# A change to a kernel

A Trainium2 kernel in raw Bass. Each change is traced through the code before it is run; then its result is given, and at the end why.

## The inputs

The reference program's inputs, by name, type and shape:

~~~text
x: float32 [6250, 256]
src: int32 [106250]
dst: int32 [106250]
L0_gnn_W1: float32 [256, 256]
L0_gnn_b1: float32 [256]
L0_gnn_W2: float32 [256, 256]
L0_gnn_b2: float32 [256]
L0_mix_Wq: float32 [256, 256]
L0_mix_Wkv: float32 [512, 256]
L0_mix_Wproj: float32 [256, 256]
L0_mix_bproj: float32 [256]
L0_ffn_router_w: float32 [32, 256]
L0_ffn_router_b: float32 [32]
L0_ffn_W1: float32 [32, 256, 64]
L0_ffn_b1: float32 [32, 64]
L0_ffn_W2: float32 [32, 64, 256]
L0_ffn_b2: float32 [32, 256]
~~~

## The kernel

This version passes the check below. Parts that the changes do not touch are left out, as marked.

~~~python
from contextlib import ExitStack
import concourse.bass as bass
from concourse import mybir
ALU = mybir.AluOpType
ACT = mybir.ActivationFunctionType
F32 = mybir.dt.float32
I32 = mybir.dt.int32
U32 = mybir.dt.uint32
N, D = 6250, 256
NB, NS = 125, 50
E = 106250
GC = 18
NG = 49
GE = 128 * GC
EC = NG * GC
FC = 16
FG = 52
FE = 128 * FC
EF = FG * FC
ROW = 10
ER = E // 128
NR = ER // ROW
NR2 = NR + 1
CUTS = (0, 4, 12, NG)
LATE = 5
AT_ONCE = 16
BY_STEP = 5
PEEL = 16
NI = NS // 2
NW = NI * GC
QP = (NG + 1) // 2
RING = 8
TAIL = QP % RING
DH = 32
NE, H = 32, 64
YW = 2 * D + 2
W1_AT = -(-NE * (D + 1) // YW)
FIRST = 14080
FREE = FIRST // YW
PG = 80
CH = PG // 2
XR = D + 4
C_MEAN, C_VAR, C_RSTD, C_ID = D, D + 1, D + 2, D + 3
C_EXP = C_VAR
NOBODY = 1 << 20
XB = 8
WL = 7
BEHIND = 4288
AHEAD = 1
EARLY = 6
G = NS // 2
PASS = 5
UN = 8
EPS = 1e-5
BF16 = mybir.dt.bfloat16
F32R = mybir.dt.float32r
def wait(eng, sem, value):
    if isinstance(value, int) and value <= 0:
        return
    eng.wait_ge(sem, value)
def run(eng, n, stages, peel=4):
    run_mixed(eng, [(lag, n, work) for lag, work in stages], peel)
def run_mixed(eng, stages, peel, once={}):
    turns = (min(lag + n for lag, n, _ in stages) - peel) // 2
    def static(step):
        for lag, n, work in stages:
            if 0 <= step - lag < n:
                work(step - lag, (step - lag) % 2)
        if step in once:
            once[step]()
    assert all(not peel <= step < peel + 2 * turns for step in once)
    assert peel >= max(lag for lag, _, _ in stages) + 2
    for step in range(peel):
        static(step)
    with eng.Fori(0, turns) as i:
        for u in range(peel, peel + 2):
            for lag, n, work in stages:
                work(i * 2 + (u - lag), (u - lag) % 2)
    for step in range(peel + 2 * turns, max(lag + n for lag, n, _ in stages)):
        static(step)
def of_pair(work):
    def both(s, par):
        if par:
            work(s)
    return both
def run8(eng, n, stages):
    lag = max(l for l, _ in stages)
    def static(step):
        for l, work in stages:
            if 0 <= step - l < n:
                work(step - l, (step - l) % XB, (step - l) // XB)
# ... lines 92 to 99 left out
def ring(q):
    return q % RING if q < QP - TAIL else RING + q - (QP - TAIL)
def place_of(q):
    return 2 if q == QP - 1 else q % 2
def of_step(q):
    return range(min(2, NG - 2 * q))
def gps_layer(nc, x, src, dst, pairs, wkv, wyz, wq, wproj, bias3, rw, rb, w1, w2, out):
    y_table = nc.dram_tensor("y_table", [N, 2 * D], F32).ap()
    tokens_in = nc.dram_tensor("tokens_in", [PG * 128, XR], F32).ap()
    with ExitStack() as ctx:
        def sb(name, shape, dt=F32):
            return ctx.enter_context(nc.sbuf_tensor(name, shape, dt))
        def sem(name):
            return ctx.enter_context(nc.semaphore(name))
        ps = ctx.enter_context(nc.psum_tensor("ps", [128, 8, 512], F32))
        x_sb = sb("x_sb", [NB, NS, XR])
        routed = sb("routed", [128, 2, NI, NG])
        ident = sb("ident", [128, 128])
# ... lines 118 to 127 left out
        def rt(name, shape, dt=F32):
            return routing.enter_context(nc.sbuf_tensor(name, shape, dt))[:]
# ... lines 130 to 142 left out
        before = rt("before", [128, 128], BF16)
# ... lines 144 to 178 left out
        def pb(name, shape, dt=F32):
            return phase.enter_context(nc.sbuf_tensor(name, shape, dt))[:]
        prep = ExitStack()
        def prep_buffer(name, dt=F32):
            return prep.enter_context(nc.sbuf_tensor(name, [128, EC], dt))
        dst_rows = prep.enter_context(nc.sbuf_tensor("dst_rows", [128, ER], I32))
        row_i = prep.enter_context(nc.sbuf_tensor("row_i", [128, NR], I32))
        below = prep.enter_context(nc.sbuf_tensor("below", [128, NG * NR2], BF16))[:].rearrange("p (w k) -> p w k", w=NG)
        prep.enter_context(nc.sbuf_tensor("first_queries", [128, 512], F32))
        ends = prep.enter_context(nc.sbuf_tensor("ends", [128, 2 * EC], I32))[:].rearrange("p (e k) -> p e k", k=2)
# ... lines 189 to 192 left out
        w_raw = prep.enter_context(nc.sbuf_tensor("w_raw", [128, 2, 2, 2 * D], F32))
        wq_raw = prep.enter_context(nc.sbuf_tensor("wq_raw", [128, 2, D], F32))
# ... lines 195 to 204 left out
        wkv_h, wkv_l, wyz_h, wyz_l = (first.enter_context(nc.sbuf_tensor(n, [128, 2, 2 * D], F32R))[:]
                                      for n in ("wkv_h", "wkv_l", "wyz_h", "wyz_l"))
        wq_h, wq_l = (first.enter_context(nc.sbuf_tensor(n, [128, 2, D], F32R))[:] for n in ("wq_h", "wq_l"))
# ... lines 208 to 268 left out
        phase.close()
        s_in, s_w, s_id, s_c = sem("s_in"), sem("s_w"), sem("s_id"), sem("s_c")
        v_bias, v_st, v_ag, v_rs, a_xn = sem("v_bias"), sem("v_st"), sem("v_ag"), sem("v_rs"), sem("a_xn")
        p_b, pe_tr, pe_kv, pe_yz = sem("p_b"), sem("pe_tr"), sem("pe_kv"), sem("pe_yz")
        a_kx, p_kf, a_v, a_y, v_base, pe_cx = (sem(n) for n in (
            "a_kx", "p_kf", "a_v", "a_y", "v_base", "pe_cx"))
        v_cx, v_bd, pe_ct, v_ct, pe_m, v_m = (sem(n) for n in (
            "v_cx", "v_bd", "pe_ct", "v_ct", "pe_m", "v_m"))
        pe_q, a_ql, a_qp, a_qx, p_qf, pe_ks, v_ks, v_pr, v_rd = (sem(n) for n in (
            "pe_q", "a_ql", "a_qp", "a_qx", "p_qf", "pe_ks", "v_ks", "v_pr", "v_rd"))
        v_mx, v_rc, v_qs, pe_qt, a_qt, pe_at, v_at, a_nm, a_less, s_in0 = (sem(n) for n in (
            "v_mx", "v_rc", "v_qs", "pe_qt", "a_qt", "pe_at", "v_at", "a_nm", "a_less", "s_in0"))
        s_e, p_ix, v_sub, v_oh, pe_e, v_agg = (sem(n) for n in (
            "s_e", "p_ix", "v_sub", "v_oh", "pe_e", "v_agg"))
        g_in = [sem(f"g_in{k}") for k in range(UN)]
        p_ve, a_kp = sem("p_ve"), sem("a_kp")
        s_rt, s_ew, f_st, f_ag, f_mean, f_rs, f_xf, f_tr, f_xt, f_lg, f_lb = (sem(n) for n in (
            "s_rt", "s_ew", "f_st", "f_ag", "f_mean", "f_rs", "f_xf", "f_tr", "f_xt", "f_lg", "f_lb"))
        z_out, f_top, f_oe, pe_rank, f_pg, f_up, f_slot, p_eid, v_tok = (sem(n) for n in (
            "z_out", "f_top", "f_oe", "pe_rank", "f_pg", "f_up", "f_slot", "p_eid", "v_tok"))
        p_k, p_w, sc_out, f_nx, pe_xs, a_xs, a_wx, pe_hid, v_hid, pe_ys, v_ys = (sem(n) for n in (
            "p_k", "p_w", "sc_out", "f_nx", "pe_xs", "a_xs", "a_wx", "pe_hid", "v_hid", "pe_ys", "v_ys"))
        xs_in = [sem(f"xs_in{k}") for k in range(XB)]
        o_out = [sem(f"o_out{k}") for k in range(XB)]
        alone_a, alone_v, alone_gp = sem("alone_a"), sem("alone_v"), sem("alone_gp")
        r_ld, r_pad, r_v, pe_rows, r_fit, pe_fit = (sem(n) for n in (
            "r_ld", "r_pad", "r_v", "pe_rows", "r_fit", "pe_fit"))
        r_rows, r_start = sem("r_rows"), sem("r_start")
        r_win = [sem(f"r_win{k}") for k in range(3)]
        r_oh, r_pre, pe_rk, r_prod, r_r, r_ohr, v_val, pe_rt, a_rv, r_ready = (sem(n) for n in (
            "r_oh", "r_pre", "pe_rk", "r_prod", "r_r", "r_ohr", "v_val", "pe_rt", "a_rv", "r_ready"))
        a_hi, v_lo, v_o, pe_a, a_cn, pe_d, v_cm, v_cr, v_ev, x1_ready = (sem(n) for n in (
            "a_hi", "v_lo", "v_o", "pe_a", "a_cn", "pe_d", "v_cm", "v_cr", "v_ev", "x1_ready"))
        v_cols = sem("v_cols")
        p_one, b_rc, b_x1, q_c = sem("p_one"), sem("b_rc"), sem("b_x1"), sem("q_c")
        s_wr, a_wh, p_wl, v_xl, a_rl, a_xh, r_prep = (sem(n) for n in (
            "s_wr", "a_wh", "p_wl", "v_xl", "a_rl", "a_xh", "r_prep"))
        y_out = [sem(f"y_out{k}") for k in range(2)]
        w_in = g_in + [sem(f"w_in{k}") for k in range(-(-NG // WL) - UN)]
        x_v = x.rearrange("(b s) d -> b s d", s=NS)
        y_v = y_table.rearrange("(b s) d -> b s d", s=NS)
        in_v = tokens_in.rearrange("(t p) d -> p t d", p=128)
        BANK = (0, 1, 7)
        HALVES = ((0, 112), (112, NB))
        block = ctx.enter_context(nc.Block())
        def load_edges(eng, t_src, t_dst, done):
            last = E - (FG - 1) * FE
            rows = last // FC
            for t, w in ((t_src, src), (t_dst, dst)):
                eng.dma_start(t[:, 0:(FG - 1) * FC].rearrange("p (g c) -> p g c", c=FC),
                              w[0:(FG - 1) * FE].rearrange("(g p c) -> p g c", p=128, c=FC)).then_inc(done, 16)
                eng.dma_start(t[0:rows, (FG - 1) * FC:EF],
                              w[(FG - 1) * FE:(FG - 1) * FE + rows * FC].rearrange("(p c) -> p c", c=FC)).then_inc(done, 16)
                eng.dma_start(t[rows:rows + 1, (FG - 1) * FC:(FG - 1) * FC + last - rows * FC],
                              w[(FG - 1) * FE + rows * FC:E].rearrange("(p c) -> p c", p=1)).then_inc(done, 16)
        @block.sync
        def _(sp):
            def load_window(w, begin):
                sp.dma_start(ends[:, w * GC:(w + 1) * GC], pairs[bass.ds(begin, GE), :].rearrange("(p c) k -> p c k", c=GC)
                             ).then_inc(r_win[sum(w >= c for c in CUTS[1:])], 16)
            sp.dma_start(dst_rows[:], dst[0:128 * ER].rearrange("(p c) -> p c", c=ER)).then_inc(r_ld, 16)
            for a, b in HALVES:
                sp.dma_start(x_sb[a:b, 0:EARLY, 0:D], x_v[a:b, 0:EARLY]).then_inc(s_in0, 16)
            load_window(0, 0)
            sp.wait_ge(r_start, 1)
            def load_windows(w0, w1):
                for w in range(w0, w1):
                    load_window(w, sp.value_load(starts[0:1, w:w + 1], min_val=0, max_val=E - GE))
            def load_rest():
                sp.dma_start(bias_sb[:], bias3.rearrange("a d -> () a d").to_broadcast([128, 3, D])).then_inc(s_w, 16)
                sp.dma_start(wp_sb[:], wproj.rearrange("(c p) o -> p c o", p=128)).then_inc(s_w, 16)
                sp.dma_start(rw_sb[:], rw.rearrange("(c p) o -> p c o", p=128)).then_inc(s_rt, 16)
                sp.dma_start(rb_sb[:], rb.rearrange("n -> () n").to_broadcast([128, NE])).then_inc(s_rt, 16)
            load_windows(1, AT_ONCE)
            def store_y(s, par):
                sp.wait_ge(a_hi, s + 1)
                sp.wait_ge(v_lo, s + 1)
                sp.dma_start(y_v[:, bass.ds(s, 1), :], yt[:, par:par + 1, :].bitcast(F32)).then_inc(y_out[par], 16)
            def more_windows(k):
                return lambda: load_windows(AT_ONCE + k * BY_STEP, min(AT_ONCE + (k + 1) * BY_STEP, NG))
            turns = -(-(NG - AT_ONCE) // BY_STEP)
            run_mixed(sp, [(0, NS, store_y)], turns + 1, {**{k: more_windows(k) for k in range(turns)}, turns: load_rest})
            for k in range(2):
                sp.wait_ge(y_out[k], 16 * NS // 2)
# ... lines 353 to 358 left out
                sp.wait_ge(pe_d, (NI - 1) * QP + (W1_AT + 1) // 2)
            with sp.If(fast == 0):
                sp.wait_ge(x1_ready, 1)
            sp.dma_start(w2_sb, w2).then_inc(s_ew, 16)
            with sp.If(fast == 1):
                sp.wait_ge(pe_d, (NI - 1) * QP + (W1_AT * YW + 2 * NE * H) // (2 * YW) + 1)
            sp.dma_start(w1_sb, w1).then_inc(s_ew, 16)
            def load(c, k, r):
                wait(sp, o_out[k], r * 32)
                sp.dma_start(xs[:, k], in_v[:, bass.ds(c * 2, 2)]).then_inc(xs_in[k], 16)
            sp.wait_ge(sc_out, 16 * NS)
            run8(sp, CH, [(0, load)])
            for k in range(XB):
                sp.wait_ge(o_out[k], 32 * (CH // XB))
        @block.gpsimd
        def _(gp):
            gp.memset(row_w[:], 1000.0).then_inc(r_pad, 1)
            gp.iota(iota_w[:], [[1, NG], [0, 2]], base=0, channel_multiplier=0, allow_small_or_imprecise_dtypes=True).then_inc(r_pad, 1)
            gp.memset(ones_f[:], 1.0).then_inc(r_pad, 1)
            gp.memset(ident[:], 0.0).then_inc(q_c, 1)
            gp.memset(ident_b[:], 0.0).then_inc(q_c, 1)
            gp.memset(before[:], 1.0).then_inc(q_c, 1)
            gp.memset(restart[:], 1.0).then_inc(q_c, 1)
            gp.memset(mhalf[:], -0.5).then_inc(q_c, 1)
            gp.memset(nobody[:], 0.0).then_inc(q_c, 1)
            for a, b in HALVES:
                gp.dma_start(x_sb[a:b, EARLY:NS, 0:D], x_v[a:b, EARLY:NS]).then_inc(s_in, 16)
            gp.wait_ge(q_c, 6)
            for m in (ident, ident_b):
                gp.affine_select(out=m[:], in_=m[:], compare_op=ALU.not_equal, fill=1.0, base=0,
                                 pattern=[[-1, 128]], channel_multiplier=1).then_inc(q_c, 1)
            gp.affine_select(out=before[:], in_=before[:], compare_op=ALU.is_gt, fill=0.0, base=0,
                             pattern=[[1, 128]], channel_multiplier=-1).then_inc(q_c, 1)
            gp.memset(restart[:].rearrange("p (i c) -> p i c", c=GC)[:, :, 0:1], 0.0).then_inc(q_c, 1)
            for t, pattern, base, mult in ((iota_b, [[1, 256]], 1, 0), (iota_r, [[1, 128], [0, 2]], 0, 0),
                                           (iota_i, [[1, NI], [0, GC]], -NI, 0), (base_f, [[128, NG]], -1, 0)):
                gp.iota(t[:], pattern, base=base, channel_multiplier=mult, allow_small_or_imprecise_dtypes=True).then_inc(q_c, 1)
            gp.memset(nobody[:, C_ID:C_ID + 1].bitcast(I32), NOBODY).then_inc(q_c, 1)
            gp.iota(x_sb[:, :, C_ID:C_ID + 1].bitcast(I32), [[1, NS], [0, 1]], base=0, channel_multiplier=NS).then_inc(q_c, 1)
            gp.memset(hm0[:], 1.0).then_inc(s_id, 1)
            gp.memset(vv[:], 1.0).then_inc(s_id, 1)
            gp.wait_ge(s_id, 2)
            gp.affine_select(out=hm0[:].rearrange("p (a b) -> p a b", b=DH), in_=hm0[:].rearrange("p (a b) -> p a b", b=DH),
                             compare_op=ALU.is_ge, fill=0.0, base=0,
                             pattern=[[-DH, 128 // DH], [0, DH]], channel_multiplier=1).then_inc(s_id, 1)
            gp.wait_ge(s_id, 3)
            gp.affine_select(out=hmask[:].rearrange("p (a b) -> p a b", b=DH), in_=hm0[:].rearrange("p (a b) -> p a b", b=DH),
                             compare_op=ALU.is_ge, fill=0.0, base=DH - 1,
                             pattern=[[DH, 128 // DH], [0, DH]], channel_multiplier=-1).then_inc(s_id, 1)
            def root1(s):
                gp.wait_ge(v_ag, s + 1)
                wait(gp, v_rs, s - 1)
                gp.sem_inc(alone_gp, 1)
                gp.tensor_scalar(ve[:], mv[:, :, 1:2].rearrange("p t a -> p (t a)"), EPS, None, ALU.add).then_inc(p_ve, 2)
                gp.wait_ge(p_ve, s + 1)
                wait(gp, a_xn, s - 1)
                gp.tensor_tensor(rs[:], ve[:], mhalf[0:NB].to_broadcast([NB, 2]), ALU.pow).then_inc(v_rs, 2)
            def add_root(s, par):
                gp.wait_ge(a_y, s + 1)
                gp.wait_ge(a_xn, s + 1)
                gp.tensor_tensor(x_sb[:, s, 0:D], x_sb[:, s, 0:D], z[:, par], ALU.add).then_inc(v_base, 1)
            def add_keys(s, par):
                gp.wait_ge(a_kp, s + 1)
                gp.wait_ge(a_kx, s + 1)
                gp.tensor_tensor(kf[:, par], kf[:, par], kx[:, par], ALU.add).then_inc(p_kf, 1)
            def add_exponents(s, par):
                gp.wait_ge(a_qx, s + 1)
                gp.wait_ge(a_qp, s + 1)
                gp.tensor_tensor(qf_all[:, s, :], qf_all[:, s, :], qx[:, par], ALU.add).then_inc(p_qf, 1)
            def low_weights():
                for k, (h, l, w) in enumerate(((wkv_h, wkv_l, w_raw[:, 0]), (wyz_h, wyz_l, w_raw[:, 1]), (wq_h, wq_l, wq_raw[:]))):
                    gp.wait_ge(a_wh, k + 1)
                    gp.tensor_tensor(l, w, h.bitcast(F32), ALU.subtract).then_inc(p_wl, 1)
            low_weights()
            run_mixed(gp, [(AHEAD, NS, of_pair(root1)), (AHEAD + 4, NS, add_keys), (AHEAD + 4, NS, add_root), (AHEAD + 4, NS, add_exponents)], PEEL)
            gp.wait_ge(s_w, 32)
            gp.tensor_tensor(biast, bias_sb[:, 0], bias_sb[:, 1], ALU.add).then_inc(v_bias, 1)
            gp.wait_ge(v_bias, 1)
            gp.tensor_tensor(bias[:], biast, bias_sb[:, 2], ALU.add).then_inc(v_bias, 1)
            gp.wait_ge(v_bias, 2)
            for k in range(2):
                gp.wait_ge(y_out[k], 16 * NS // 2)
            gp.wait_ge(r_fit, 1)
            def windows(k):
                a, b = k * WL, min(k * WL + WL, NG)
                whole = min(b, N // 128)
                gp.dma_start(yy[:, a:whole, 0:2 * D], y_table[a * 128:whole * 128].rearrange("(w p) d -> p w d", p=128)).then_inc(w_in[k], 16)
                if b > whole:
                    gp.dma_start(yy[0:N - whole * 128, whole, 0:2 * D], y_table[whole * 128:N]).then_inc(w_in[k], 16)
            gp.wait_ge(v_base, NS)
            gp.wait_ge(pe_cx, NS)
            gp.wait_ge(p_qf, NS)
            gp.wait_ge(a_rv, NG)
            fast = gp.value_load(fits[0:1, 0:1], min_val=0, max_val=1)
            with gp.If(fast == 1):
                gp.memset(yy[:, 0:FREE, 2 * D:YW].bitcast(F32), 1.0).then_inc(p_one, 1)
                for k in range(-(-NG // WL)):
                    b = min(k * WL + WL, NG)
                    wait(gp, v_qs, min(-(-(b * YW - FIRST) // (2 * D)), G))
                    if b == NG:
                        gp.memset(yy[:, NG - 1, :].bitcast(F32), 0.0).then_inc(p_one, 1)
# ... lines 460 to 462 left out
            def add_bias(g):
                pair = x_sb[:, g * 2:g * 2 + 2, 0:D]
                gp.tensor_tensor(pair, pair, bias[0:NB].rearrange("p (a d) -> p a d", a=1).to_broadcast([NB, 2, D]), ALU.add).then_inc(p_b, 1)
            gp.wait_ge(v_at, G)
# ... lines 467 to 475 left out
            with gp.If(fast == 0):
# ... lines 477 to 501 left out
                STEPS = EF // UN
# ... lines 503 to 508 left out
            def root(g):
                for t in range(2):
                    s = g * 2 + t
                    gp.wait_ge(f_mean, g + 1)
                    gp.sem_inc(alone_gp, 1)
                    gp.tensor_scalar(fve[:, t:t + 1], x_sb[:, s, C_VAR:C_VAR + 1], EPS, None, ALU.add).then_inc(p_ve, 1)
                    gp.wait_ge(p_ve, s + 1 + NS)
                    gp.tensor_tensor(x_sb[:, s, C_RSTD:C_RSTD + 1], fve[:, t:t + 1], mhalf[0:NB], ALU.pow).then_inc(f_rs, 1)
            def expert_ids(g):
                gp.wait_ge(f_top, g * 4 + 4)
                gp.tensor_scalar(x_sb[:, g * 2:g * 2 + 2, C_EXP].bitcast(I32), best, -1.0, float(NE), ALU.mult, ALU.add).then_inc(p_eid, 1)
            def send(g):
                gp.wait_ge(f_slot, g + 1)
                gp.wait_ge(p_eid, g + 1)
                gp.wait_ge(f_rs, g * 2 + 2)
                for s in range(g * 2, g * 2 + 2):
                    gp.sem_inc(alone_gp, 1)
                    gp.indirect_dma_start(tokens_in, bass.IndirectOffsetOnAxis(ap=slot_u[:, s:s + 1], axis=0), x_sb[:, s, :], None).then_inc(sc_out, 16)
            gp.wait_ge(z_out, 32)
            for g in range(G):
# ... lines 529 to 539 left out
            def put(c, k, r):
                gp.wait_ge(v_ys, c + 1)
                for t in range(2):
                    gp.sem_inc(alone_gp, 1)
                    gp.indirect_dma_start(out, bass.IndirectOffsetOnAxis(ap=xs[:, k, t, C_ID:C_ID + 1].bitcast(U32), axis=0),
                                          ys[:, k, t, :], None, bounds_check=N - 1, oob_is_err=False).then_inc(o_out[k], 16)
            run8(gp, CH, [(0, put)])
        @block.scalar
        def _(act):
            def store_slots(g, par):
                act.wait_ge(pe_rt, g + 1)
                act.copy(routed[:, :, :, bass.ds(g, 1)].rearrange("p k i a -> p k (i a)"),
                         ps[:, 7, 0:2 * NI].rearrange("p (k i) -> p k i", k=2)).then_inc(a_rv, 1)
            def less_mean(s):
                act.wait_ge(v_ag, s + 1)
                wait(act, a_nm, s - 1)
                act.activation(less[:], mv[:, :, 0:1].rearrange("p t a -> p (t a)"), ACT.Copy, scale=-1.0).then_inc(a_less, 2)
            def norm(s):
                act.wait_ge(v_rs, s + 1)
                act.wait_ge(a_less, s + 1)
                wait(act, a_xn, s - 1)
                for t in range(2):
                    act.activation(nm[:, t:t + 1], less[:, t:t + 1], ACT.Copy, scale=rs[:, t:t + 1]).then_inc(a_nm, 1)
                wait(act, pe_tr, s - 1)
                act.wait_ge(a_nm, s + 1)
                for t in range(2):
                    act.activation(xn[:, t], x_sb[:, s - 1 + t, 0:D], ACT.Identity, bias=nm[:, t:t + 1], scale=rs[:, t:t + 1]).then_inc(a_xn, 1)
            def xt_high(s, par):
                act.wait_ge(pe_tr, s + 1)
                wait(act, pe_yz, s - 1)
                act.copy(xt_h[:, par], ps[:, 0, 0:250].rearrange("p (c n) -> p c n", c=2)).then_inc(a_xh, 1)
            def kv_act(s, par):
# ... lines 572 to 580 left out
                act.activation(qx[:, par], ps[0:NB, 0, 256:512], ACT.Relu, scale=-1.0).then_inc(a_ql, 1)
                if isinstance(s, int) and s == 0:
                    act.wait_ge(r_prep, 1)
                    act.wait_ge(p_wl, 3)
                if isinstance(s, int) and s == 11:
                    act.wait_ge(r_prep, 2)
                act.activation(qf_all[:, s, :], ps[0:NB, 0, 256:512], ACT.Relu).then_inc(a_qp, 1)
# ... lines 588 to 591 left out
                act.wait_ge(pe_yz, s + 1)
                if isinstance(s, int):
                    wait(act, y_out[par], s // 2 * 16)
                else:
# ... lines 596 to 605 left out
            act.wait_ge(s_id, 4)
            run_mixed(act, [(AHEAD + 1, NS, of_pair(norm)), (LATE + 2, NG, store_slots), (AHEAD + 3, NS, kv_act), (AHEAD + 2, NS, xt_high),
                            (AHEAD, NS, of_pair(less_mean))], PEEL)
            def keep_turned(g, par):
                act.wait_ge(pe_qt, g + 1)
                wait(act, pe_at, g - 1)
                act.copy(qsT[:, par].rearrange("p c n -> p (c n)"), ps[:, 2 + par, 0:500]).then_inc(a_qt, 1)
# ... lines 613 to 615 left out
            def counts(n, par):
                act.wait_ge(pe_a, n + 1)
                wait(act, pe_d, n - 1)
                act.copy(cnt_T[par][:].rearrange("p t h n -> p (t h n)"), ps[:, BANK[par], 0:(256 if par == 2 else 512)]).then_inc(a_cn, 1)
            def tokens(g):
                act.wait_ge(f_tr, g + 1)
                wait(act, f_lg, g)
                act.copy(xfT.rearrange("p c n -> p (c n)"), ps[:, 4, 0:500]).then_inc(f_xt, 1)
# ... lines 624 to 626 left out
                def block_counts(i):
                    for q in range(QP):
                        counts(i * QP + q, place_of(q))
                        if q == 15:
                            tokens(i - 1)
# ... lines 632 to 639 left out
            def pick(c, k, r):
                act.wait_ge(xs_in[k], r * 16 + 16)
                wait(act, pe_ys, c - 3)
                act.sem_inc(alone_a, 1)
                for t in range(2):
                    e = act.value_load(xs[0:1, k, t, C_EXP:C_EXP + 1].bitcast(I32), min_val=0, max_val=NE - 1)
                    act.copy(w1_x[:, k % 4 * 2 + t], w1_sb[:, :, bass.ds(e, 1), :].rearrange("p c e h -> p c (e h)"))
                    act.copy(w2_x[:, k % 4 * 2 + t], w2_sb[:, bass.ds(e, 1), :].rearrange("p e d -> p (e d)")).then_inc(a_wx, 1)
            def turned(c, k, r):
                act.wait_ge(pe_xs, c + 1)
                wait(act, pe_hid, c - 1)
                act.copy(xsT[:, k % 2].rearrange("p t c n -> p (t c n)"), ps[:, k % 2, :]).then_inc(a_xs, 1)
# ... lines 652 to 655 left out
        def _(pe):
            def fit():
                pe.wait_ge(r_ready, 1)
                pe.matmul(ps[0:1, 5, 0:2], ones_f[:, 0:1], good[:, 0:2], start=True, stop=True).then_inc(pe_fit, 1)
# ... lines 660 to 663 left out
            def ranks(g, par):
                pe.wait_ge(r_pre, g + 1)
                wait(pe, r_prod, g)
                total = pre[par][:].rearrange("p (i c) -> p i c", c=GC)[:, :, GC - 1:GC].to_broadcast([128, NI, GC])
                pe.matmul(ps[:, 1, 0:NW], before[:], total, start=True, stop=False)
                pe.matmul(ps[:, 1, 0:NW], ident_b[:], pre[par][:], start=False, stop=True).then_inc(pe_rk, 1)
            def route(g, par):
                pe.wait_ge(r_ohr, g + 1)
                pe.wait_ge(v_val, g + 1)
                wait(pe, a_rv, g)
                for c in range(GC):
                    mm = pe.matmul(ps[:, 7, 0:2 * NI], ohr[par][:, c // 2, :, c % 2], vals[par][:, :, :, c].rearrange("p k i -> p (k i)"),
                                   start=(c == 0), stop=(c == GC - 1))
                mm.then_inc(pe_rt, 1)
            def tr(s, par):
                pe.wait_ge(a_xn, s + 1)
                wait(pe, v_xl, s)
                wait(pe, a_qp, s)
                for c in range(2):
                    mm = pe.transpose(ps[:, 0, c * NB:(c + 1) * NB], xn[:, par, c * 128:(c + 1) * 128], ident[0:NB, 0:NB])
                mm.then_inc(pe_tr, 1)
            def project(out, par, w_h, w_l):
                for n, (t, w) in enumerate(((xt_h, w_h), (xt_h, w_l), (xt_l, w_h))):
                    for c in range(2):
                        mm = pe.matmul(out, t[:, par, c, :], w[:, c, :], start=(n == 0 and c == 0), stop=(n == 2 and c == 1))
                return mm
            def kvyz(s, par):
                pe.wait_ge(a_xh, s + 1)
                pe.wait_ge(v_xl, s + 1)
                if isinstance(s, int) and s == 0:
                    pe.wait_ge(p_wl, 3)
                wait(pe, a_kp, s - 1)
# ... lines 696 to 702 left out
            def context(s, par):
                pe.wait_ge(p_kf, s + 1)
                pe.wait_ge(a_v, s + 1)
                if isinstance(s, int) and s == 0:
                    pe.wait_ge(s_id, 4)
                for c in range(2):
                    mm = pe.matmul(ps[:, 6, c * 129:(c + 1) * 129], kf[:, par, c * 128:(c + 1) * 128], vv[:, par, c * 129:(c + 1) * 129],
                                   start=(isinstance(s, int) and s == 0 and c == 0), stop=(isinstance(s, int) and s == NS - 1),
                                   skip_group_check=True)
                mm.then_inc(pe_cx, 1)
            run_mixed(pe, [(LATE + 2, NG, route), (AHEAD + 5, NS, context), (AHEAD + 3, NS, kvyz), (AHEAD + 2, NS, tr), (LATE, NG, ranks)],
                      PEEL)
            pe.wait_ge(s_w, 32)
            pe.wait_ge(v_cx, 2)
# ... lines 717 to 728 left out
            def turn_queries(g, par):
                pe.wait_ge(v_qs, g + 1)
                wait(pe, a_qt, g - 1)
                for c in range(2):
                    for t in range(2):
                        mm = pe.transpose(ps[:, 2 + par, c * 250 + t * NB:c * 250 + (t + 1) * NB], qs[:, par, t, c * 128:(c + 1) * 128],
                                          ident[0:NB, 0:NB])
                mm.then_inc(pe_qt, 1)
            def att(g, par):
                pe.wait_ge(a_qt, g + 1)
                wait(pe, v_at, g - 1)
                if isinstance(g, int) and g == 0:
                    pe.wait_ge(v_m, 1)
                for t in range(2):
                    for c in range(2):
                        mm = pe.matmul(ps[0:NB, 6 + par, t * 256:(t + 1) * 256],
                                       qsT[:, par, c, t * NB:(t + 1) * NB], msb[:, c, :],
                                       start=(c == 0), stop=(c == 1))
                mm.then_inc(pe_at, 1)
# ... lines 748 to 750 left out
            def count(n, q):
                pe.wait_ge(v_o, n + 1)
                wait(pe, a_cn, n - 1)
                buf = ring(q)
                for t in of_step(q):
                    mm = pe.matmul(ps[:, BANK[place_of(q)], t * 256:(t + 1) * 256], oht[:, buf, t, :], ohs[:, buf, t, :], start=True, stop=True)
                mm.then_inc(pe_a, 1)
            def add_up(n, q, first, last):
                pe.wait_ge(a_cn, n + 1)
                for t in of_step(q):
                    g = q * 2 + t
                    for h in range(2):
                        w = cnt_T[place_of(q)][:, t, h, 0:NB + 1]
                        pe.matmul(ps[0:NB + 1, 2 + h, 0:D + 2], w, yy[:, g, D:YW], start=(first and t == 0), stop=False)
                        mm = pe.matmul(ps[0:NB + 1, 2 + h, 0:D], w, yy[:, g, 0:D], start=False, stop=(last and g == NG - 1))
                mm.then_inc(pe_d, 1)
            def turn(g):
                pe.wait_ge(f_xf, g * 2 + 2)
                wait(pe, f_xt, g)
                for c in range(2):
                    for t in range(2):
                        mm = pe.transpose(ps[:, 4, c * 250 + t * NB:c * 250 + (t + 1) * NB], fxf[:, t, c * 128:(c + 1) * 128],
                                          ident[0:NB, 0:NB])
                mm.then_inc(f_tr, 1)
            def logits(g):
                pe.wait_ge(f_xt, g + 1)
                wait(pe, f_lb, g)
                for t in range(2):
                    for c in range(2):
                        mm = pe.matmul(ps[0:NB, 5, t * NE:(t + 1) * NE], xfT[:, c, t * NB:(t + 1) * NB], rw_sb[:, c, :],
                                       start=(c == 0), stop=(c == 1))
                mm.then_inc(f_lg, 1)
            def ranks(g):
                pe.wait_ge(f_oe, g + 1)
                wait(pe, f_pg, g * 6)
                pe.matmul(ps[0:NB, 6, 0:2 * NE], earlier[0:NB, 0:NB], oe.rearrange("p t e -> p (t e)"), start=True, stop=False)
                pe.matmul(ps[0:NB, 6, NE:2 * NE], ones_b[0:NB, 0:NB], oe[:, 0], start=False, stop=True)
                for t in range(2):
                    mm = pe.matmul(ps[0:NB, 6, 2 * NE:3 * NE], ones_b[0:NB, 0:NB], oe[:, t], start=(t == 0), stop=(t == 1))
                mm.then_inc(pe_rank, 1)
            def block_sums(i, windows, older):
                n0 = i * QP
                def ready(q):
                    if windows:
                        for k in range(2 * q // WL, min(2 * q + 1, NG - 1) // WL + 1):
                            pe.wait_ge(w_in[k], 32 if k == (NG - 1) // WL else 16)
                        if q == 0:
                            pe.wait_ge(p_one, 1)
                        if q == FREE // 2:
                            pe.wait_ge(p_one, 3)
                for q in range(QP):
                    count(n0 + q, q)
                    if q == 1 and not windows:
                        if older:
                            logits(i - 2)
# ... lines 806 to 809 left out
                    if not windows:
                        if q == 10 and older:
                            ranks(i - 2)
                        if q == 14:
# ... lines 814 to 828 left out
            def edges(it, first, last):
                for k in range(UN):
                    pe.wait_ge(g_in[k], it * 16 + 16)
                    pe.wait_ge(v_oh, it * UN + k + 1)
                    for c in range(PASS):
                        pe.matmul(ps[0:NB, c, 0:D + 1], oneh[:, k % 2, c * NB:(c + 1) * NB], grow[:, k, D:2 * D + 1],
                                  start=(first and k == 0), stop=False, skip_group_check=True)
                        mm = pe.matmul(ps[0:NB, c, 0:D], oneh[:, k % 2, c * NB:(c + 1) * NB], grow[:, k, 0:D],
                                       start=False, stop=(last and k == UN - 1), skip_group_check=True)
                    mm.then_inc(pe_e, 1)
            STEPS = EF // UN
            with pe.If(fast == 0):
                pe.wait_ge(s_c, 4)
                def one_pass(r):
                    wait(pe, v_agg, r)
                    edges(r * STEPS, True, False)
                    with pe.Fori(1, STEPS - 1) as j:
                        edges(r * STEPS + j, False, False)
                    edges(r * STEPS + (STEPS - 1), False, True)
# ... lines 848 to 859 left out
            def turn_sorted(c, k, r):
                pe.wait_ge(f_nx, c * 2 + 2)
                wait(pe, a_xs, c - 1)
                for t in range(2):
                    for h in range(2):
                        mm = pe.transpose(ps[:, k % 2, (t * 2 + h) * 128:(t * 2 + h + 1) * 128], xsn[:, k % 2, t, h * 128:(h + 1) * 128], ident[:])
                mm.then_inc(pe_xs, 1)
            def hidden(c, k, r):
                pe.wait_ge(a_xs, c + 1)
                pe.wait_ge(a_wx, c * 2 + 2)
                wait(pe, v_hid, (c - 1) * 2)
                for t in range(2):
                    for h in range(2):
                        mm = pe.matmul(ps[0:H, 2 + k % 2, t * 128:(t + 1) * 128], w1_x[:, k % 4 * 2 + t, h, :], xsT[:, k % 2, t, h, :],
                                       start=(h == 0), stop=(h == 1))
                mm.then_inc(pe_hid, 1)
            def outputs(c, k, r):
                pe.wait_ge(v_hid, c * 2 + 2)
                wait(pe, v_ys, c - 1)
                for t in range(2):
                    mm = pe.matmul(ps[:, 4 + k % 2, t * D:(t + 1) * D], hT[:, k % 2, t, :], w2_x[:, k % 4 * 2 + t, 0:D], start=True, stop=True)
                mm.then_inc(pe_ys, 1)
# ... lines 882 to 884 left out
        def _(v):
            steps = [0]
            def then(ins):
                steps[0] += 1
                ins.then_inc(r_v, 1)
                v.wait_ge(r_v, steps[0])
# ... lines 891 to 907 left out
            def prepare(part):
                w0, w1 = CUTS[part], CUTS[part + 1]
                a, b = w0 * GC, w1 * GC
                v.wait_ge(r_win[part], 16 * (w1 - w0))
                then(v.tensor_scalar(nb_i[:, a:b], src_i[:, a:b], (NS + 1) / 2, 1.0 / NS, ALU.add, ALU.mult))
                then(v.scalar_tensor_tensor(tile_f[:, a:b], nb_i[:, a:b], -float(NS), src_i[:, a:b], ALU.mult, ALU.add))
# ... lines 914 to 922 left out
            def first_part():
                v.wait_ge(q_c, 15)
                prepare(0)
            def second_part():
                prepare(1)
            def third_part():
                prepare(2)
                v.sem_inc(r_prep, 1)
            def checks():
                then(v.tensor_reduce(good[:, 1:2], valid[:], mybir.AxisListType.X, ALU.add))
                v.wait_ge(r_r, NG)
                then(v.tensor_reduce(top[:, 0:1], rank[:], mybir.AxisListType.X, ALU.max))
                v.tensor_scalar(good[:, 0:1], top[:, 0:1], 127.0, None, ALU.is_le).then_inc(r_ready, 1)
            def fit():
                v.wait_ge(pe_fit, 1)
                then(v.tensor_scalar(top[0:1, 1:2], ps[0:1, 5, 0:1], 128.0, None, ALU.is_equal))
                then(v.tensor_scalar(top[0:1, 2:3], ps[0:1, 5, 1:2], float(E), None, ALU.is_equal))
                v.tensor_tensor(fits[:], top[0:1, 1:2], top[0:1, 2:3], ALU.mult).then_inc(r_fit, 1)
            def hot_block(g, par):
                wait(v, r_prod, g - 1)
                col = blk[:, bass.ds(g * GC, GC)].rearrange("p (a c) -> p a c", a=1).to_broadcast([128, NI, GC])
                v.tensor_tensor(ohI[par].rearrange("p (i c) -> p i c", c=GC), col, iota_i.rearrange("p (i c) -> p i c", c=GC),
                                ALU.is_equal).then_inc(r_oh, 1)
            def count_own(g, par):
                v.wait_ge(r_oh, g + 1)
                wait(v, pe_rk, g - 1)
                v.sem_inc(alone_v, 1)
                v.tensor_tensor_scan(pre[par], restart, ohI[par], 0.0, ALU.mult, ALU.add).then_inc(r_pre, 1)
            def values(g, par):
                v.wait_ge(r_oh, g + 1)
                wait(v, pe_rt, g - 1)
                over_k = [128, 2, NI, GC]
                col = vds[:, :, bass.ds(g * GC, GC)].rearrange("p k (a c) -> p k a c", a=1).to_broadcast(over_k)
                own = ohI[par].rearrange("p (k i c) -> p k i c", k=1, c=GC).to_broadcast(over_k)
                v.tensor_tensor(vals[par], own, col, ALU.mult).then_inc(v_val, 1)
            def pick_rank(g, par):
                v.wait_ge(pe_rk, g + 1)
                wait(v, r_r, g - 1)
                v.scalar_tensor_tensor(prod[par], ps[:, 1, 0:NW], -1.0, ohI[par], ALU.add, ALU.mult).then_inc(r_prod, 1)
            def sum_rank(g, par):
                v.wait_ge(r_prod, g + 1)
                with nc.allow_low_precision(reason="one term is not zero, and ranks up to 256 are exact"):
                    v.tensor_reduce(rank[:, bass.ds(g * GC, GC)], prod[par].rearrange("p (i c) -> p c i", c=GC),
                                    mybir.AxisListType.X, ALU.add).then_inc(r_r, 1)
            def hot_rank(g, par):
                v.wait_ge(r_r, g + 1)
                wait(v, pe_rt, g - 1)
                over_c = [128, GC // 2, 128, 2]
                col = rank[:, bass.ds(g * GC, GC)].rearrange("p (c a b) -> p c a b", a=1, b=2).to_broadcast(over_c)
                slots = iota_r.rearrange("p (a r b) -> p a r b", a=1, b=2).to_broadcast(over_c)
                v.tensor_tensor(ohr[par], col, slots, ALU.is_equal).then_inc(r_ohr, 1)
            def stats1(s, par):
                if isinstance(s, int) and s == 0:
                    v.wait_ge(s_in0, 32)
                if isinstance(s, int) and s == EARLY:
                    v.wait_ge(s_in, 32)
                v.sem_inc(alone_v, 1)
                v.bn_stats(st[:, par], x_sb[:, s, 0:D]).then_inc(v_st, 1)
            def stats2(s, par):
                v.wait_ge(v_st, s + 1)
                wait(v, p_ve, s - 1)
                wait(v, a_less, s - 1)
                v.sem_inc(alone_v, 1)
                v.bn_aggr(mv[:, par], st[:, par]).then_inc(v_ag, 1)
            def xt_low(s, par):
                v.wait_ge(a_xh, s + 1)
                wait(v, pe_yz, s - 1)
                v.tensor_tensor(xt_l[:, par], ps[:, 0, 0:250].rearrange("p (c n) -> p c n", c=2), xt_h[:, par].bitcast(F32),
                                ALU.subtract).then_inc(v_xl, 1)
            def low(s, par):
                v.wait_ge(a_hi, s + 1)
                v.wait_ge(a_y, s + 1)
                v.tensor_tensor(yt[:, par, 0:D], ps[0:NB, 4 + par, 0:D], yt[:, par, D:2 * D].bitcast(F32), ALU.subtract).then_inc(v_lo, 1)
            run_mixed(v, [(AHEAD, NS, stats1), (LATE + 1, NG, pick_rank), (AHEAD, NS, stats2),
                          (AHEAD + 3, NS, xt_low), (LATE, NG, hot_block), (LATE + 1, NG, sum_rank), (LATE, NG, count_own), (LATE, NG, values), (LATE + 1, NG, hot_rank), (AHEAD + 4, NS, low)],
                      PEEL, {LATE - 1: first_part, LATE + 2: second_part, LATE + 9: third_part})
            v.wait_ge(pe_cx, NS)
            v.wait_ge(s_id, 4)
            for c in range(2):
                v.tensor_copy(cx[:, c], ps[:, 6, c * 129:(c + 1) * 129]).then_inc(v_cx, 1)
            v.wait_ge(v_cx, 2)
            for c in range(2):
                v.tensor_tensor(cbd[:, c], cx[:, c, 0:128], hmask[:], ALU.mult).then_inc(v_bd, 1)
# ... lines 1006 to 1016 left out
            def keep_merged():
                v.wait_ge(pe_m, 1)
                v.tensor_copy(msb[:].rearrange("p c n -> p (c n)"), ps[:, 4, :]).then_inc(v_m, 1)
            heads = [NB, 2 * D // DH, DH]
            def of_group(g):
                return qf_all[:, bass.ds(g * 2, 2), :]
            def weigh(g, par):
                v.tensor_tensor(pr[:, par], of_group(g), ks_b.rearrange("p (a d) -> p a d", a=1).to_broadcast([NB, 2, D]), ALU.mult).then_inc(v_pr, 1)
            def add_heads(g, par):
                v.wait_ge(v_pr, g + 1)
                v.tensor_reduce(den[:, par].rearrange("p t h -> p (t h)"), pr[:, par].rearrange("p t (h d) -> p (t h) d", d=DH),
                                mybir.AxisListType.X, ALU.add).then_inc(v_rd, 1)
            def bounded(g, par):
                v.wait_ge(v_rd, g + 1)
                v.tensor_scalar(den[:, par], den[:, par], 1e-6, None, ALU.max).then_inc(v_mx, 1)
            def invert(g, par):
                v.wait_ge(v_mx, g + 1)
                v.reciprocal(rden[:, par], den[:, par]).then_inc(v_rc, 1)
            def scale(g, par):
                v.wait_ge(v_rc, g + 1)
                wait(v, pe_qt, g - 1)
                v.tensor_tensor(qs[:, par].rearrange("p t (h d) -> p (t h) d", d=DH), of_group(g).rearrange("p t (h d) -> p (t h) d", d=DH),
                                rden[:, par].rearrange("p t (h a) -> p (t h) a", a=1).to_broadcast(heads), ALU.mult).then_inc(v_qs, 1)
            def add_attention(g, par):
                v.wait_ge(pe_at, g + 1)
                pair = x_sb[:, bass.ds(g * 2, 2), 0:D]
                v.tensor_tensor(pair, pair, ps[0:NB, 6 + par, :].rearrange("p (t d) -> p t d", t=2), ALU.add).then_inc(v_at, 1)
            def columns(i):
                wait(v, v_o, i * QP)
                v.tensor_copy(cols[:], routed[:, :, bass.ds(i, 1), :].rearrange("p k a g -> p k (a g)")).then_inc(v_cols, 1)
                v.wait_ge(v_cols, i + 1)
            def hot_slots(n, q, buf):
                wait(v, pe_a, n - (RING - 1))
                for t in of_step(q):
                    c = q * 2 + t
                    v.tensor_scalar(oht[:, buf, t, :], iota_b[:, 0:128], cols[:, 0, c:c + 1], None, ALU.is_equal)
                    last = v.tensor_scalar(ohs[:, buf, t, :], iota_b[:], cols[:, 1, c:c + 1], None, ALU.is_equal)
                last.then_inc(v_o, 1)
            attention = [(lag, G, work) for lag, work in ((0, weigh), (1, invert), (4, add_attention), (0, add_heads), (1, scale), (0, bounded))]
            def first_slots(k):
                def begin():
                    if k == 0:
                        columns(0)
                    for q in (2 * k, 2 * k + 1):
                        hot_slots(q, q, ring(q))
                return begin
            with v.If(fast == 1):
                run_mixed(v, attention, 8, {1: keep_merged, G: first_slots(0), G + 1: first_slots(1), G + 2: first_slots(2)})
            with v.If(fast == 0):
                run_mixed(v, attention, 8, {1: keep_merged})
            def means(i):
                v.wait_ge(pe_d, i * QP + QP)
                v.wait_ge(p_b, i + 1)
                v.tensor_scalar(cm[:], ps[0:NB, 2:4, D], 1.0, None, ALU.max).then_inc(v_cm, 1)
                v.wait_ge(v_cm, i + 1)
                v.reciprocal(cr[:], cm[:]).then_inc(v_cr, 1)
                v.wait_ge(v_cr, i + 1)
                for h in range(2):
                    last = v.scalar_tensor_tensor(x_sb[:, i * 2 + h, 0:D], ps[0:NB, 2 + h, 0:D], cr[:, h:h + 1], x_sb[:, i * 2 + h, 0:D],
                                                  ALU.mult, ALU.add)
                last.then_inc(v_ev, 1)
            def add_bias(g):
                pair = x_sb[:, bass.ds(g * 2, 2), 0:D]
                v.tensor_tensor(pair, pair, bias[0:NB].rearrange("p (a d) -> p a d", a=1).to_broadcast([NB, 2, D]), ALU.add).then_inc(p_b, 1)
            def stats(g):
                v.sem_inc(alone_v, 1)
                for t in range(2):
                    s = g * 2 + t
                    v.bn_stats(fst[:, t], x_sb[:, s, 0:D]).then_inc(f_st, 1)
                    v.wait_ge(f_st, s + 1)
                    wait(v, f_mean, g)
                    v.sem_inc(alone_v, 1)
                    v.bn_aggr(fmv[:, t], fst[:, t]).then_inc(f_ag, 1)
                v.wait_ge(f_ag, g * 2 + 2)
                v.tensor_copy(x_sb[:, bass.ds(g * 2, 2), C_MEAN:C_MEAN + 2], fmv).then_inc(f_mean, 1)
            def norm2(g):
                v.wait_ge(f_rs, g * 2 + 2)
                wait(v, f_tr, g)
                for t in range(2):
                    s = g * 2 + t
                    v.tensor_scalar(fxf[:, t], x_sb[:, s, 0:D], x_sb[:, s, C_MEAN:C_MEAN + 1], x_sb[:, s, C_RSTD:C_RSTD + 1],
                                    ALU.subtract, ALU.mult).then_inc(f_xf, 1)
            over_t = [NB, 2, NE]
            def of_experts(a):
                return a.rearrange("p (a e) -> p a e", a=1).to_broadcast(over_t)
            def of_tokens(a):
                return a.rearrange("p (t a) -> p t a", a=1).to_broadcast(over_t)
# ... lines 1104 to 1129 left out
            def slots(g):
                open_t = of_experts(open_e)
                v.wait_ge(f_pg, g * 6 + 6)
                for t in range(2):
                    last = v.scalar_tensor_tensor(over[:, t], fresh[:, t], 0.0, gap_e, ALU.is_ge, ALU.mult)
                last.then_inc(v_tok, 1)
                v.tensor_tensor(slot_e, fresh, open_t, ALU.add).then_inc(v_tok, 1)
                v.wait_ge(v_tok, g * 4 + 2)
                v.tensor_tensor(over, over, slot_e, ALU.add).then_inc(v_tok, 1)
                v.wait_ge(v_tok, g * 4 + 3)
                v.tensor_tensor(slot_e, over, oe, ALU.mult).then_inc(v_tok, 1)
            def place(g):
                slots(g)
                v.wait_ge(v_tok, g * 4 + 4)
                with nc.allow_low_precision(reason="slots are whole numbers below 2**14"):
                    v.tensor_reduce(slot_u[:, bass.ds(g * 2, 2)], slot_e, mybir.AxisListType.X, ALU.add).then_inc(f_slot, 1)
                v.scalar_tensor_tensor(last_e, new_e, 0.0, end_e, ALU.is_gt, ALU.mult).then_inc(f_up, 1)
                v.scalar_tensor_tensor(free_e, new_e, -128.0, want_e, ALU.mult, ALU.add).then_inc(f_up, 1)
                v.tensor_copy(used, end_e[:, NE - 1:NE]).then_inc(f_up, 1)
                v.wait_ge(f_up, g * 4 + 3)
                v.scalar_tensor_tensor(open_e, last_e, 128.0, open_e, ALU.mult, ALU.max).then_inc(f_up, 1)
                v.wait_ge(f_up, g * 4 + 4)
            with v.If(fast == 1):
# ... lines 1153 to 1160 left out
                def block_step(i, older):
                    columns(i)
                    for q in range(QP):
                        hot_slots(i * QP + q, q, ring(q))
                        if q == 3:
                            means(i - 1)
                            v.wait_ge(v_ev, i)
                            stats(i - 1)
                        if q == 6 and older:
                            choose(i - 2)
                        if q == 11:
                            norm2(i - 1)
                        if q == 15 and older:
                            pages(i - 2)
                        if q == 19 and older:
                            place(i - 2)
                        if q == 22:
# ... lines 1178 to 1192 left out
            with v.If(fast == 0):
# ... lines 1194 to 1196 left out
                STEPS = EF // UN
                def hot(it, j):
                    for k in range(UN):
                        v.wait_ge(pe_e, it * UN + k - 1)
                        v.tensor_scalar(oneh[:, k % 2], nodes[:].rearrange("p a b -> p (a b)"),
                                        srcf[:, bass.ds(j * UN + k, 1)], None, ALU.is_equal).then_inc(v_oh, 1)
                def one_pass(r):
                    v.wait_ge(v_sub, r + 1)
                    for k in range(UN):
                        wait(v, pe_e, r * STEPS * UN + (k - 1 if k >= 2 else 0))
                        v.tensor_scalar(oneh[:, k % 2], nodes[:].rearrange("p a b -> p (a b)"), srcf[:, k:k + 1], None, ALU.is_equal).then_inc(v_oh, 1)
                    with v.Fori(1, STEPS) as j:
                        hot(r * STEPS + j, j)
                    v.wait_ge(pe_e, r * STEPS * UN + STEPS * UN)
                    v.tensor_copy(agg2[:, bass.ds(r * PASS, PASS), :], ps[0:NB, 0:PASS, 0:D + 1]).then_inc(v_agg, 1)
                    v.wait_ge(v_oh, r * STEPS * UN + STEPS * UN)
                    v.tensor_scalar(srcf[:], srcf[:], -float(PASS), None, ALU.add).then_inc(v_sub, 1)
# ... lines 1214 to 1224 left out
                with v.Fori(0, NS) as t:
                    v.scalar_tensor_tensor(x_sb[:, t, 0:D], agg2[:, t, 0:D], rc[:, bass.ds(t, 1)], x_sb[:, t, 0:D], ALU.mult, ALU.add).then_inc(b_x1, 1)
                v.wait_ge(b_x1, NS)
                v.sem_inc(x1_ready, 1)
                def router(g, older):
                    stats(g)
                    if older:
                        place(g - 1)
                    norm2(g)
                    choose(g)
                    pages(g)
# ... lines 1236 to 1239 left out
            def norm_sorted(c, k, r):
                v.wait_ge(xs_in[k], r * 16 + 16)
                wait(v, pe_xs, c - 1)
                for t in range(2):
                    v.tensor_scalar(xsn[:, k % 2, t], xs[:, k, t, 0:D], xs[:, k, t, C_MEAN:C_MEAN + 1], xs[:, k, t, C_RSTD:C_RSTD + 1],
                                    ALU.subtract, ALU.mult).then_inc(f_nx, 1)
            def hidden_out(c, k, r):
                v.wait_ge(pe_hid, c + 1)
                wait(v, pe_ys, c - 1)
                for t in range(2):
                    v.tensor_scalar(hT[0:H, k % 2, t, :], ps[0:H, 2 + k % 2, t * 128:(t + 1) * 128], w2_x[0:H, k % 4 * 2 + t, D:D + 1], 0.0,
                                    ALU.add, ALU.max).then_inc(v_hid, 1)
            def experts_out(c, k, r):
                v.wait_ge(pe_ys, c + 1)
                wait(v, o_out[k], r * 32)
                v.scalar_tensor_tensor(ys[:, k], ps[:, 4 + k % 2, :].rearrange("p (t d) -> p t d", d=D), 0.0, xs[:, k, :, 0:D],
                                       ALU.max, ALU.add).then_inc(v_ys, 1)
            v.wait_ge(p_w, 1)
            run8(v, CH, [(4, experts_out), (0, norm_sorted), (2, hidden_out)])
_OUT = ((N, D), "float32")
def kernel(**inputs):
# ... lines 1261 to 1276 left out
    for name, v in lay.items():
        v = np.ascontiguousarray(v)
        arrays[f"in_{name}"] = v
        args.append(nc.dram_tensor(f"in_{name}", v.shape, mybir.dt.from_np(v.dtype), kind="ExternalInput").ap())
    args.append(nc.dram_tensor("out_0", _OUT[0], F32, kind="ExternalOutput").ap())
# ... lines 1282 to 1285 left out
~~~

## The check

Each version is built for the chip and then run in the instruction-level simulator with its race detector on. The run must end, and the outputs must be finite and agree with the reference within bounds. A version can fail by a data race, a semaphore race, a deadlock, NaN or inf, wrong values, a read of memory that it has not written, or a refusal by the build. The simulator fills memory that was never written with NaN and refuses most reads of bytes that still belong to an earlier tile.

## Change 1, to the kernel above

~~~diff
--- before.py
+++ after.py
@@ -48,6 +48,7 @@
 BEHIND = 4288
 AHEAD = 1
 EARLY = 6
+SOON = 16
 G = NS // 2
 PASS = 5
 UN = 8
@@ -299,7 +300,7 @@
             "r_oh", "r_pre", "pe_rk", "r_prod", "r_r", "r_ohr", "v_val", "pe_rt", "a_rv", "r_ready"))
         a_hi, v_lo, v_o, pe_a, a_cn, pe_d, v_cm, v_cr, v_ev, x1_ready = (sem(n) for n in (
             "a_hi", "v_lo", "v_o", "pe_a", "a_cn", "pe_d", "v_cm", "v_cr", "v_ev", "x1_ready"))
-        v_cols = sem("v_cols")
+        v_cols, s_late = sem("v_cols"), sem("s_late")
         p_one, b_rc, b_x1, q_c = sem("p_one"), sem("b_rc"), sem("b_x1"), sem("q_c")
         s_wr, a_wh, p_wl, v_xl, a_rl, a_xh, r_prep = (sem(n) for n in (
             "s_wr", "a_wh", "p_wl", "v_xl", "a_rl", "a_xh", "r_prep"))
@@ -382,7 +383,7 @@
             gp.memset(mhalf[:], -0.5).then_inc(q_c, 1)
             gp.memset(nobody[:], 0.0).then_inc(q_c, 1)
             for a, b in HALVES:
-                gp.dma_start(x_sb[a:b, EARLY:NS, 0:D], x_v[a:b, EARLY:NS]).then_inc(s_in, 16)
+                gp.dma_start(x_sb[a:b, EARLY:SOON, 0:D], x_v[a:b, EARLY:SOON]).then_inc(s_in, 16)
             gp.wait_ge(q_c, 6)
             for m in (ident, ident_b):
                 gp.affine_select(out=m[:], in_=m[:], compare_op=ALU.not_equal, fill=1.0, base=0,
@@ -429,8 +430,12 @@
                 for k, (h, l, w) in enumerate(((wkv_h, wkv_l, w_raw[:, 0]), (wyz_h, wyz_l, w_raw[:, 1]), (wq_h, wq_l, wq_raw[:]))):
                     gp.wait_ge(a_wh, k + 1)
                     gp.tensor_tensor(l, w, h.bitcast(F32), ALU.subtract).then_inc(p_wl, 1)
+            def load_late_x():
+                gp.wait_ge(r_win[0], 16 * CUTS[1])
+                for a, b in HALVES:
+                    gp.dma_start(x_sb[a:b, SOON:NS, 0:D], x_v[a:b, SOON:NS]).then_inc(s_late, 16)
             low_weights()
-            run_mixed(gp, [(AHEAD, NS, of_pair(root1)), (AHEAD + 4, NS, add_keys), (AHEAD + 4, NS, add_root), (AHEAD + 4, NS, add_exponents)], PEEL)
+            run_mixed(gp, [(AHEAD, NS, of_pair(root1)), (AHEAD + 4, NS, add_keys), (AHEAD + 4, NS, add_root), (AHEAD + 4, NS, add_exponents)], PEEL, {AHEAD + 2: load_late_x})
             gp.wait_ge(s_w, 32)
             gp.tensor_tensor(biast, bias_sb[:, 0], bias_sb[:, 1], ALU.add).then_inc(v_bias, 1)
             gp.wait_ge(v_bias, 1)
@@ -976,6 +981,8 @@
                     v.wait_ge(s_in0, 32)
                 if isinstance(s, int) and s == EARLY:
                     v.wait_ge(s_in, 32)
+                if isinstance(s, int) and s == SOON - 2:
+                    v.wait_ge(s_late, 32)
                 v.sem_inc(alone_v, 1)
                 v.bn_stats(st[:, par], x_sb[:, s, 0:D]).then_inc(v_st, 1)
             def stats2(s, par):
~~~

### Trace

1. Hunks in order.
 - Hunk 1 adds `SOON = 16`.
 - Hunk 2 adds the semaphore `s_late` beside `v_cols`.
 - Hunk 3 shortens the two Pool loads from slices 6..49 to slices 6..15 of `x_sb`, still with `s_in`.
 - Hunk 4 adds `load_late_x`, which waits for `r_win[0]` at `16 * CUTS[1]` and then loads slices 16..49 in two DMAs with `s_late`. It is passed to the Pool `run_mixed` under key `AHEAD + 2`.
 - Hunk 5 adds `v.wait_ge(s_late, 32)` to `stats1` at static `s == SOON - 2`.

2. Names and build-time checks. `SOON` is a module constant. `load_late_x` is defined in the Pool block before its use. `run_mixed(eng, stages, peel, once={})` takes the dictionary fourth. Its assertion needs each key outside `[peel, peel + 2 * turns)`. The Pool key is 3 and the peel is 16, so it is outside. The peel also satisfies `peel >= max(lag) + 2`: the largest Pool lag is 5. No buffer grows.

3. Semaphore count. Does one more exceed the 256 per core that the Trainium skill gives in its overview? The printed lists give 4+5+4+6+6+9+10+6 = 50, then 8 for `g_in`, 2, 11, 9 and 11 to reach 91, 16 for `xs_in` and `o_out` (107), 3, 6, 2, 3, 10 and 10 (141), then `v_cols`, 4, 7 and 2 (155). `w_in` adds `range(7 - 8)`, which is empty. With `s_late` the printed total is 156, below the 256 on the core, of which some are reserved.

4. Coverage of the data. Sync loads slices 0..5 (`EARLY`), Pool loads 6..15 and later 16..49. `HALVES` is (0,112) and (112,125), so all 125 partitions are covered. The union is 0..49 with no gap or overlap. Both sides of each DMA use the same shape, for example `[112, 34, 256]`, and the same F32 type. These are SBUF destinations issued by Pool, a legal software-generated copy.

5. Does the static wait really execute? `stats1` has lag 1 on Vector, and `static(step)` runs for steps 0..15. Step 15 gives `s = 14`, an integer equal to `SOON - 2`. The loop starts at step 16 with `s = i*2 + 15`, a register expression for which `isinstance(s, int)` is false. A wait at `s == 16` would never be emitted, but 14 is the last static even slice and is emitted. The loop then reads slice 15 and next slice 16, both behind that wait. `s == EARLY` is 6 at step 7, also static, and it now covers 6..15.

6. Counts. `s_in` gets two increments of 16, so the wait at 32 is still the complete total. `s_late` gets 2 × 16 = 32 and is awaited at 32. The DMA page of the Trainium skill warns that a shared semaphore can reach an intermediate value through other transfers. Here the awaited value is the sum of all increments, so only full completion of both meets it.

7. The wait on `r_win[0]`. `load_window` uses index `sum(w >= c for c in CUTS[1:])` with cuts 4, 12, 49. Windows 0, 1, 2, 3 give index 0, windows 4..11 give 1, and the rest give 2. `r_win[0]` therefore ends at exactly 64, which equals `16 * CUTS[1]`. The Vector `prepare(0)` waits for the same 16 × 4. The value is reachable and no later increment exists.

8. Can Pool's new wait close a cycle? Pool steps: at step 2 `of_pair(root1)` runs `root1(1)`, at step 3 `s = 2` has par 0 and does nothing, then `load_late_x` waits. Step 4 would run `root1(3)`. While Pool waits, sync must finish windows 0..3. Window 0 is issued at once; windows 1..3 follow `sp.wait_ge(r_start, 1)` inside `load_windows(1, AT_ONCE)`, with no store or other wait between.

9. Who raises `r_start` is in an omitted part. What bounds it is Vector: `first_part` is in its `once` at key `LATE - 1` = 4, and its `prepare(0)` waits for `r_win[0]` at 64. What Vector needs from Pool before then: `r_pad` at 3, `q_c` at 15, `p_ve` for `stats2(3)`, which is `s - 1` = 2, and the `xt_low(0)` chain. `root1(1)` raises `p_ve` to 2 and `v_rs` to 2. `xt_low(0)` needs `a_xh` 1, from `xt_high(0)`, from `tr(0)`, from `a_xn`, from `norm(1)`, which needs `v_rs` 2 and `a_less` 2. None of these needs `root1(3)`.

10. The count of 15 for `q_c`: six memsets, two selects, one select, one restart memset, four iotas, one `nobody` memset and one `x_sb` iota make 16, one more than 15. The wait therefore tolerates the last one missing, and all 16 precede the Pool loop. The next Vector need of Pool is `stats2(4)` at step 5, `p_ve` at 3, which comes after `first_part` has itself met `r_win[0]`. So the new Pool wait asks for nothing that Vector did not already require at that stage.

11. Does Vector's wait for `s_late` at step 15 block Pool's issue? Pool issues at step 3, after `low_weights()`, whose `a_wh` waits precede the loop in both versions. Nothing before the issue needs Vector beyond `stats2(1)`. Vector may be as far as step 15 while the transfer flies, and no other engine holds the DMA.

12. Other readers of late slices. ScalarE `norm(17)` reads slices 16 and 17 after `v_rs` 18, raised by `root1(17)` after `v_ag` 18. `stats2(17)` follows `v_st` 18, and `bn_stats` of slice 16 follows the `s_late` wait on Vector. Pool `add_root(16)` waits for `a_xn` 17, which again goes back through `norm(17)`. Later readers and writers follow `v_base` or these chains.

13. Concurrent accesses during the late transfer. Vector, ScalarE and Pool touch slices at most 15 before `s_late` is met, while the DMA writes from 16 up. The Pool iota writes column `C_ID` = 259, and the DMA writes columns 0..255, so the bytes are disjoint. The router statistics write columns from 256 much later. No clash of bytes appears.

14. Weighing. The riskiest new access is the write of slices 16..49 against the dynamic `bn_stats` in Vector's loop; `if isinstance(s, int) and s == SOON - 2` closes it because 14 is still peeled. The only residue is the unseen producer of `r_start`, bounded by Vector's own equal wait. The forecast is that the version passes.

Verdict before the run: it passes the check (chance of passing: 93 in 100).

### Result

The version passed the check.

## Why change 1 passed

A near version failed with a semaphore race:

~~~text
SemaphoreRace: DVE (I-7573) waits for semaphore $100 s_in >= 32, which can be met by Pool (I-938) (incremented it to 16), Pool (I-939) (incremented it to 32) and also by Pool (I-973) (incremented it to 48), Pool (I-974) (incremented it to 64): on hardware the wait may pass after either.
~~~

From that version to this one:

~~~diff
--- before.py
+++ after.py
@@ -301,5 +301,5 @@
         a_hi, v_lo, v_o, pe_a, a_cn, pe_d, v_cm, v_cr, v_ev, x1_ready = (sem(n) for n in (
             "a_hi", "v_lo", "v_o", "pe_a", "a_cn", "pe_d", "v_cm", "v_cr", "v_ev", "x1_ready"))
-        v_cols = sem("v_cols")
+        v_cols, s_late = sem("v_cols"), sem("s_late")
         p_one, b_rc, b_x1, q_c = sem("p_one"), sem("b_rc"), sem("b_x1"), sem("q_c")
         s_wr, a_wh, p_wl, v_xl, a_rl, a_xh, r_prep = (sem(n) for n in (
@@ -434,5 +434,5 @@
                 gp.wait_ge(r_win[0], 16 * CUTS[1])
                 for a, b in HALVES:
-                    gp.dma_start(x_sb[a:b, SOON:NS, 0:D], x_v[a:b, SOON:NS]).then_inc(s_in, 16)
+                    gp.dma_start(x_sb[a:b, SOON:NS, 0:D], x_v[a:b, SOON:NS]).then_inc(s_late, 16)
             low_weights()
             run_mixed(gp, [(AHEAD, NS, of_pair(root1)), (AHEAD + 4, NS, add_keys), (AHEAD + 4, NS, add_root), (AHEAD + 4, NS, add_exponents)], PEEL, {AHEAD + 2: load_late_x})
@@ -983,5 +983,5 @@
                     v.wait_ge(s_in, 32)
                 if isinstance(s, int) and s == SOON - 2:
-                    v.wait_ge(s_in, 64)
+                    v.wait_ge(s_late, 32)
                 v.sem_inc(alone_v, 1)
                 v.bn_stats(st[:, par], x_sb[:, s, 0:D]).then_inc(v_st, 1)
~~~

The delicate place is the completion count for the load of `x_sb`, which is now split. Vector reads slice `EARLY` = 6 behind `v.wait_ge(s_in, 32)`, while the late DMAs may already be in flight: nothing on Pool waits for the first pair before `load_late_x` issues the second.

The near version let both pairs increment `s_in`. Its message lists Pool increments to 16 and 32, then I-973 and I-974 to 48 and 64, all able to meet DVE's `s_in >= 32`. The late pair could therefore supply counts while slices 6 to 15 were still landing. The message gives the ambiguity. The Trainium skill's DMA page gives the rule: engines finish independently, and two in-flight DMAs sharing a semaphore can fill each other's count.

In the passing version `.then_inc(s_late, 16)` leaves `s_in` with exactly 2 × 16 = 32 increments and gives `s_late` exactly 32. Each wait equals its semaphore's whole total, so only both transfers of that pair can meet it.

`if isinstance(s, int) and s == SOON - 2` then emits the second wait in peeled step 15, at s = 14, ahead of the dynamic read of slice 16. Pool's wait on `r_win[0]` is for 64, its full total.

The trace in hindsight. The forecast was right. Step 6 decided it: both waits equal their full totals, 32 and 32, which is exactly what the near version's `s_in` lacked. Step 5 closed the other risk, since s = 14 is static and slice 16 comes in the loop.

Recounted: 156 semaphores, 64 on `r_win[0]`, 16 increments of `q_c`.

Steps 9 and 10 rest partly on a left-out line, the producer of `r_start`. The pass settles in the simulator the doubt about a deadlock at `load_late_x`; timing on a chip is not run.

To carry over. When one load is split into an early and a late part that can be in flight together, check that no wait for the early part can be met by increments of the late part. Check also that a wait guarded by `isinstance(s, int)` falls on a peeled step before the first late read.
